# Two-layer cross-attention decoder with mixture-of-experts and a shared expert

A Trainium2 kernel in raw Bass, and a series of changes to it. Each change is traced through the code, then its result is given.

The kernel runs two decoder layers over 32 row blocks, taken as 16 pairs; each layer has layernorm, 16-head cross-attention, routing and a mixture of experts, and layer 1 adds a shared expert. TensorE makes all matrix products and transposes in eight PSUM banks, ScalarE moves PSUM to SBUF and computes exponentials and gates, VectorE does softmax statistics, layernorm, residuals and routing, and GpSimd masks keys, normalises probabilities and gathers expert rows by indirect DMA. Each engine has its own unrolled ends and a `Fori` loop over pairs or expert turns. Named counting semaphores order every transfer between engines, and `drain` or a self-wait orders dependent VectorE instructions. Buffers such as `sc`, `k1m`, `v1m` and `yin` have two slots, freed by the reader's count.

## The inputs

The reference program's inputs, by name, type and shape:

~~~text
x: float32 [32, 128, 128]
ctx_1024: float32 [32, 77, 128]
mask_SxS2_ik0: int32 [128, 77]
L0_xattn_Wq: float32 [128, 1024]
L0_xattn_bq: float32 [1024]
L0_xattn_Wk: float32 [128, 1024]
L0_xattn_bk: float32 [1024]
L0_xattn_Wv: float32 [128, 1024]
L0_xattn_bv: float32 [1024]
L0_xattn_Wo: float32 [1024, 128]
L0_xattn_bo: float32 [128]
L0_ffn_gate_w: float32 [8, 128]
L0_ffn_gate_up_w: float32 [8, 1024, 128]
L0_ffn_down_w: float32 [8, 128, 512]
L1_xattn_Wq: float32 [128, 128]
L1_xattn_bq: float32 [128]
L1_xattn_Wk: float32 [128, 128]
L1_xattn_bk: float32 [128]
L1_xattn_Wv: float32 [128, 128]
L1_xattn_bv: float32 [128]
L1_xattn_Wo: float32 [128, 128]
L1_xattn_bo: float32 [128]
L1_ffn_router_w: float32 [16, 128]
L1_ffn_gate_up_proj: float32 [16, 128, 256]
L1_ffn_down_proj: float32 [16, 128, 128]
L1_ffn_shared_gate_w: float32 [512, 128]
L1_ffn_shared_up_w: float32 [512, 128]
L1_ffn_shared_down_w: float32 [128, 512]
~~~

## The kernel

This version passes the check below. Parts that the changes do not touch are left out, as marked.

~~~python
from contextlib import ExitStack
import concourse.bass as bass
from concourse import mybir
F32 = mybir.dt.float32
I32 = mybir.dt.int32
BF16 = mybir.dt.bfloat16
ALU = mybir.AluOpType
ACT = mybir.ActivationFunctionType
AX_X = mybir.AxisListType.X
P = 128
NB = 32
SK = 77
D = 128
PAIRS = NB // 2
NH = 16
DK0 = 64
DK1 = D // NH
C0 = NH * DK0 // P
NE0 = 8
NE1 = 16
SF = 512
GROUP = 4
HALF_HEADS = NH // 2
EPS = 1e-5
SMALL_LOADS = 11
TURN = 8
HALF = TURN // 2
SCALE = 8
RL = 400
EARLY = 5
VALUE_BANKS = ((7, 3), (4, 5))
KEY_GROUPS = ((0, 3, 5), (3, 6, 6), (6, 8, 3))
RSQRT_MAGIC = float(0x5F3759DF)
TB = 3
def statistics(dve, srcs, scratch):
    n = len(srcs)
    stats, mv, v, h, y, t = scratch
    for k in range(n):
        dve.bn_stats(stats[:, k, :], srcs[k])
    dve.drain()
    for k in range(n):
        dve.bn_aggr(mv[:, k, :], stats[:, k, :])
    dve.drain()
    dve.tensor_scalar(v[:, 0:n], mv[:, 0:n, 1], EPS, None, ALU.add)
    dve.drain()
def layernorm(dve, srcs, dsts, scratch, before_write=()):
    n = len(srcs)
    stats, mv, v, h, y, t = scratch
    dve.tensor_scalar(h[:, 0:n], v[:, 0:n], -0.5, None, ALU.mult)
    dve.tensor_scalar(y[:, 0:n].bitcast(I32), v[:, 0:n].bitcast(I32), -0.5, RSQRT_MAGIC, ALU.mult, ALU.add)
    for _ in range(3):
        dve.drain()
        dve.tensor_tensor(t[:, 0:n], y[:, 0:n], y[:, 0:n], ALU.mult)
        dve.drain()
        dve.tensor_tensor(t[:, 0:n], t[:, 0:n], h[:, 0:n], ALU.mult)
        dve.drain()
        dve.scalar_tensor_tensor(out=y[:, 0:n], in0=t[:, 0:n], scalar=1.5, in1=y[:, 0:n], op0=ALU.add, op1=ALU.mult)
    dve.drain()
    for wait in before_write:
        dve.wait_ge(*wait)
    for k in range(n):
        last = dve.tensor_scalar(dsts[k], srcs[k], mv[:, k, 0:1], y[:, k:k + 1], ALU.subtract, ALU.mult)
    return last
def past(j, n):
    return not isinstance(j, int) or j >= n
class Experts:
    def __init__(self, nc, ctx, name, ne, slots, width, per_step):
# ... lines 68 to 73 left out
        def sem(what):
            return ctx.enter_context(nc.semaphore(f"{name}_{what}"))
        def sb(what, shape, dt=F32):
            return ctx.enter_context(nc.sbuf_tensor(f"{name}_{what}", shape, dt))
# ... lines 78 to 90 left out
def build(nc, a, out, stages="ABCD"):
    with ExitStack() as ctx:
        def sb(name, shape, dt=F32):
            return ctx.enter_context(nc.sbuf_tensor(name, shape, dt))
        def sem(name):
            return ctx.enter_context(nc.semaphore(name))
        ps = ctx.enter_context(nc.psum_tensor("ps", [P, 8, 512], F32))
# ... lines 98 to 126 left out
        xrows = nc.dram_tensor("xrows", (L0.tiles * P, D), F32, kind="Internal").ap()
        yrows = nc.dram_tensor("yrows", (L0.tiles * P, D), F32, kind="Internal").ap()
# ... lines 129 to 164 left out
        xrows1 = nc.dram_tensor("xrows1", (L1.tiles * P, D), F32, kind="Internal").ap()
        yrows1 = nc.dram_tensor("yrows1", (L1.tiles * P, D), F32, kind="Internal").ap()
# ... lines 167 to 195 left out
        yin_loaded = [sem(f"yin_loaded{s}") for s in range(2)]
        comb_part, comb_done = sem("comb_part"), sem("comb_done")
        zeros_set, pair_place_ready = sem("zeros_set"), sem("pair_place_ready")
        ld_small, ld_moe1 = sem("ld_small"), sem("ld_moe1")
        mask_step, v1z = sem("mask_step"), sem("v1m_zeroed")
        c = {k: sem("c_" + k) for k in (
            "xh", "xt", "xt_moved", "q", "q_moved", "k", "k_moved", "k_masked", "v", "v_moved", "v_spread", "s", "max", "sub",
            "exp", "sum", "rinv", "p", "t", "pt", "ot", "ot_moved", "wo", "wo_part", "x", "rl", "rl_moved", "stored")}
        top_exp, rows_scaled = sem("top_exp"), sem("rows_scaled")
        sh = {k: sem("sh_" + k) for k in ("gate", "up", "act", "h", "down", "added")}
        y1_loaded, final_done = [sem(f"y1_loaded{g}") for g in range(NB // GROUP)], sem("final_done")
        block = ctx.enter_context(nc.Block())
        @block.sync
        def _(sp):
# ... lines 210 to 238 left out
            with sp.Fori(0, PAIRS) as i:
                sp.wait_ge(xh_done, i + 3)
                sp.dma_start(rows_all[:, bass.ds(2 * i, 2), :], xf[:, :, :]).then_inc(xf_stored, 16)
            def move_tiles(L, xrows, yrows):
                def tiles_of(rows, g):
                    return rows[bass.ds(g * HALF * P, HALF * P), :].rearrange("(t p) d -> p t d", p=P)
                def load(g, h):
                    sp.dma_start(xg[:, h * HALF:(h + 1) * HALF, :], tiles_of(xrows, g)).then_inc(L.rows_loaded[h], 16)
                def body(i, last=False):
                    for h in range(2):
                        g = 2 * i + h
                        if not last:
                            sp.wait_ge(L.tx_ready, L.steps // 2 * (g + 1))
                            load(g + 2, h)
                        sp.wait_ge(L.y_done, L.steps // 2 * (g + 1))
                        sp.dma_start(tiles_of(yrows, g), ysb[:, h * HALF:(h + 1) * HALF, :]).then_inc(L.rows_stored[h], 16)
# ... lines 255 to 279 left out
        def _(pool):
# ... lines 281 to 310 left out
            def copy_contexts1(i):
                nc.gpsimd.tensor_copy(cpair[:, :], ctxT[:, bass.ds(i * 2 * SK, 2 * SK)]).then_inc(cp_ready, 1)
            def mask_keys(b, i, s):
                pool.wait_ge(c["k_moved"], i + 1)
                if not (isinstance(b, int) and b < 2):
                    pool.wait_ge(c["s"], b - 1)
                nc.gpsimd.tensor_tensor(k1m[:, s, :].rearrange("p (h k) -> p h k", h=NH),
                                        k1T[:, s * SK:(s + 1) * SK].unsqueeze(1).broadcast_to([P, NH, SK]),
                                        head_rows[:, :].unsqueeze(2).broadcast_to([P, NH, SK]), ALU.mult).then_inc(c["k_masked"], 1)
            def spread_values(b, i, s):
                if not (isinstance(b, int) and b < 2):
                    pool.wait_ge(c["ot"], b - 1)
                pool.wait_ge(c["v_moved"], i + 1)
                flat = v1m[:, s, :, :].rearrange("p h d -> p (h d)")
                blocks = bass.AP(flat.tensor, flat.offset, [list(flat.ap[0]), [D + DK1, NH], [1, DK1]])
                nc.gpsimd.tensor_tensor(blocks, v1[:, s, :].rearrange("p (h d) -> p h d", h=NH),
                                        bv1[:, :].rearrange("p (h d) -> p h d", h=NH), ALU.add).then_inc(c["v_spread"], 1)
            def normalise1(b, s):
                pool.wait_ge(c["rinv"], b + 1)
                for k in range(2):
                    p = sc[:, s, k * HALF_HEADS * SK:(k + 1) * HALF_HEADS * SK].rearrange("p (h k) -> p h k", h=HALF_HEADS)
                    nc.gpsimd.tensor_tensor(p, p, rinv[:, s, k * HALF_HEADS:(k + 1) * HALF_HEADS].unsqueeze(2)
                                            .broadcast_to([P, HALF_HEADS, SK]), ALU.mult).then_inc(c["p"], 1)
            def fetch_results(i, s):
                if not (isinstance(i, int) and i == 0):
                    pool.wait_ge(comb_done, 2 * i + s - 1)
                copied = 2 * i + s + 1 if isinstance(i, int) else pool.to_reg(2 * i + s + 1)
                nc.gpsimd.tensor_copy(pair_place[:, s, :].unsqueeze(1),
                                      L0.place[:, :].rearrange("p (k b) -> p b k", k=2)[:, bass.ds(2 * i + s, 1), :]
                                      ).then_inc(pair_place_ready, 1)
                pool.wait_ge(L0.rows_stored[0], 16 * L0.tiles // TURN)
                pool.wait_ge(pair_place_ready, copied)
                for k in range(2):
                    nc.gpsimd.indirect_dma_start(yin[:, s, k, :], None, yrows,
                                                 bass.IndirectOffsetOnAxis(pair_place[:, s, k:k + 1], 0)).then_inc(yin_loaded[s], 16)
            for h in range(2):
                pool.wait_ge(L0.rows_stored[h], 16 * L0.tiles // TURN)
# ... lines 348 to 360 left out
            fetch_results(2, 0)
            fetch_results(2, 1)
            normalise1(0, 0)
            spread_values(1, 0, 1)
            def body1(i, last=False, fetch=True, copy=True):
                b0, b1 = 2 * i, 2 * i + 1
                if fetch:
                    fetch_results(i + 3, 0)
                if not last:
                    mask_keys(b0 + 2, i + 1, 0)
                normalise1(b1, 1)
                if fetch:
                    fetch_results(i + 3, 1)
                if copy:
                    pool.wait_ge(c["v"], i + 2)
                    copy_contexts1(i + 2)
                if not last:
                    mask_keys(b1 + 2, i + 1, 1)
                    spread_values(b0 + 2, i + 1, 0)
                    normalise1(b0 + 2, 0)
                    spread_values(b1 + 2, i + 1, 1)
            body1(0)
            with pool.Fori(1, PAIRS - 3) as i:
                body1(i)
            body1(PAIRS - 3, fetch=False)
            body1(PAIRS - 2, fetch=False, copy=False)
# ... lines 387 to 390 left out
            for b in range(NB):
                nc.gpsimd.indirect_dma_start(y1[:, b, :], None, yrows1, bass.IndirectOffsetOnAxis(L1.place[:, b:b + 1], 0)
                                             ).then_inc(y1_loaded[b // GROUP], 16)
        @block.scalar
        def _(act):
            def move_xT(turn, lo=0, hi=4):
                act.wait_ge(xt_ready, turn + 1)
                nc.scalar.copy(xT[:, lo * P:hi * P], ps[:, 4, lo * P:hi * P]).then_inc(xt_done, 1)
            def move_q(i):
                for n, bank in enumerate((7, 5, 6, 7)):
                    act.wait_ge(q_ready, 4 * i + n + 1)
                    for c in (2 * n, 2 * n + 1):
                        last = nc.scalar.activation(qT[:, c, :], ps[:, bank, (c % 2) * 256:(c % 2) * 256 + 256], ACT.Identity,
                                                    bias=bq0[:, c:c + 1])
                    last.then_inc(q_done, 1)
            def move_v(b, s, parts=(0, 1)):
                if not (isinstance(b, int) and b < 2):
                    act.wait_ge(ot_ready, 2 * b - 2)
                for n in parts:
                    bank = VALUE_BANKS[s][n]
                    act.wait_ge(v_ready, 2 * b + n + 1)
                    nc.scalar.copy(vv[:, s, n * 512:(n + 1) * 512], ps[0:SK, bank, :]).then_inc(v_done, 1)
            def move_pT(b, g):
                act.wait_ge(t_ready, 4 * b + g + 1)
                nc.scalar.copy(pT[:, g, :], ps[0:SK, TB + g % 2, :]).then_inc(pt_done, 1)
            def move_oT(b, half):
                act.wait_ge(ot_ready, 2 * b + half + 1)
                if not (isinstance(b, int) and b == 0) and half == 0:
                    act.wait_ge(wo_ready, b)
                nc.scalar.copy(oT[:, 4 * half:4 * half + 4, :].rearrange("p c q -> p (c q)"), ps[:, 5 + half, :]).then_inc(ot_done, 1)
            def exponentials(b, s):
                act.wait_ge(sub_done, b + 1)
                nc.scalar.activation(sc[:, s, :], sc[:, s, :], ACT.Exp, scale=float(DK0) ** -0.5).then_inc(exp_done, 1)
            def body(i, first=False, last=False):
                b0, b1 = 2 * i, 2 * i + 1
                move_pT(b0, 0)
                move_pT(b0, 1)
                move_pT(b0, 2)
                move_oT(b0, 0)
                move_pT(b0, 3)
                move_oT(b0, 1)
                move_xT(i + 1, 2 if last else 0, 2 if first else 4)
                exponentials(b1, 1)
                if not last:
                    move_q(i + 1)
                move_pT(b1, 0)
                move_pT(b1, 1)
                if not last:
                    move_v(b0 + 2, 0, (0,))
                move_pT(b1, 2)
                move_oT(b1, 0)
                move_pT(b1, 3)
                if not last:
                    exponentials(b0 + 2, 0)
                move_oT(b1, 1)
                if not last:
                    move_v(b0 + 2, 0, (1,))
                    move_v(b1 + 2, 1)
            act.wait_ge(ld["wq"], 32)
            move_xT(0, 0, 2)
            move_q(0)
            move_v(0, 0)
            exponentials(0, 0)
            move_v(1, 1)
            body(0, first=True)
            with act.Fori(1, PAIRS - 1) as i:
                body(i)
            body(PAIRS - 1, last=True)
            move_xT(PAIRS + 1, 2, 4)
            def experts(L, func):
                m, w = L.per_step, L.per_step * L.width
                half = w // 2
                def move_xT(j, s):
                    act.wait_ge(L.tx_ready, j + 1)
                    if past(j, 2):
                        act.wait_ge(L.up_ready, j - 1)
                    nc.scalar.copy(xgT[:, s, 0:m * P], ps[:, 4, 0:m * P]).then_inc(L.tx_done, 1)
                def gate(j, s):
                    act.wait_ge(L.gate_ready, j + 1)
                    if past(j, 2):
                        act.wait_ge(L.h_done, j - 1)
                    nc.scalar.activation(gact[:, s, 0:w], ps[:, 2 * s, 0:w], func).then_inc(L.act_done, 1)
                def move_hT(j, s):
                    act.wait_ge(L.th_ready, j + 1)
                    if past(j, 2):
                        act.wait_ge(L.y_ready, j - 1)
                    nc.scalar.copy(hT[:, s, half:w], ps[:, 6, 0:half]).then_inc(L.th_done[1], 1)
                def move_y(j, t, i):
                    act.wait_ge(L.y_ready, j + 1)
                    if t * m % HALF == 0 and past(i, 1):
                        act.wait_ge(L.rows_stored[t * m // HALF], 16 * i)
                    nc.scalar.copy(ysb[:, t * m:(t + 1) * m, :], ps[:, 7, 0:m * D].rearrange("p (t d) -> p t d", d=D)).then_inc(L.y_done, 1)
                def body(i, first=False, last=False):
                    for t in range(L.steps):
                        j = L.steps * i + t
                        gate(j, t % 2)
                        if not (first and t == 0):
                            move_hT(j - 1, (t - 1) % 2)
                        if not (last and t == L.steps - 1):
                            move_xT(j + 1, (t + 1) % 2)
                        if t:
                            move_y(j - 1, t - 1, i)
                        elif not first:
                            move_y(j - 1, L.steps - 1, i - 1)
# ... lines 495 to 505 left out
            def move1(ready, count, dst, src, done, bias=None):
                act.wait_ge(ready, count)
                if bias is None:
                    nc.scalar.copy(dst, src).then_inc(done, 1)
                else:
                    nc.scalar.activation(dst, src, ACT.Identity, bias=bias).then_inc(done, 1)
            def move_xT1(turn, inputs=True, results=True):
                lo, hi = 0 if inputs else 2, 4 if results else 2
                act.wait_ge(c["xt"], turn + 1)
                if results:
                    nc.scalar.copy(xT_all[:, bass.ds((turn - 3) * 2 * P, 2 * P)], ps[:, 4, 2 * P:4 * P])
                nc.scalar.copy(xT[:, lo * P:hi * P], ps[:, 4, lo * P:hi * P]).then_inc(c["xt_moved"], 1)
            def move_logits1(i):
                move1(c["rl"], i + 1, logits1[:, bass.ds(2 * i, 2), :], ps[:, 5, RL:RL + 2 * NE1].rearrange("p (b e) -> p b e", e=NE1),
                      c["rl_moved"])
            def move_q1(i):
                move1(c["q"], i + 1, q1T, ps[:, 5, 0:2 * P], c["q_moved"], b1[:, 0:1])
            def move_k1(i):
                if not (isinstance(i, int) and i == 0):
                    act.wait_ge(c["k_masked"], 2 * i)
                move1(c["k"], i + 1, k1T, ps[:, 6, 0:2 * SK], c["k_moved"], b1[:, 1:2])
            def move_v1(i):
                if not (isinstance(i, int) and i == 0):
                    act.wait_ge(c["v_spread"], 2 * i)
                move1(c["v"], i + 1, v1[:, :, :].rearrange("p s d -> p (s d)"), ps[0:SK, 6, 0:2 * D], c["v_moved"])
            def move_pT1(b, g):
                move1(c["t"], 4 * b + g + 1, pT[:, g, :], ps[0:SK, TB + g % 2, :], c["pt"])
            def exponentials1(b, s):
                act.wait_ge(c["sub"], b + 1)
                nc.scalar.activation(sc[:, s, :], sc[:, s, :], ACT.Exp, scale=float(DK1) ** -0.5).then_inc(c["exp"], 1)
            def move_oT1(b, bank):
                if not (isinstance(b, int) and b == 0):
                    act.wait_ge(c["wo"], b)
                move1(c["ot"], b + 1, o1T, ps[:, bank, 0:P], c["ot_moved"])
            def body1(i, results=True, last=False):
                b0, b1_ = 2 * i, 2 * i + 1
                move_pT1(b0, 0)
                move_pT1(b0, 1)
                if not last:
                    move_k1(i + 1)
                move_pT1(b0, 2)
                exponentials1(b1_, 1)
                move_pT1(b0, 3)
                move_oT1(b0, 5)
                move_xT1(i + 1, inputs=not last, results=results)
                if not last:
                    move_v1(i + 1)
                    move_q1(i + 1)
                if results:
                    move_logits1(i - 2)
                move_pT1(b1_, 0)
                move_pT1(b1_, 1)
                move_pT1(b1_, 2)
                move_pT1(b1_, 3)
                if not last:
                    exponentials1(b0 + 2, 0)
                move_oT1(b1_, 6)
            move_k1(0)
            move_xT1(0, results=False)
# ... lines 565 to 567 left out
            body1(0, results=False)
            body1(1, results=False)
            with act.Fori(2, PAIRS - 1) as i:
                body1(i)
            body1(PAIRS - 1, last=True)
            for i in (PAIRS - 2, PAIRS - 1):
                move_xT1(i + 3, inputs=False)
                move_logits1(i)
            act.wait_ge(L1.step, 1)
            nc.scalar.activation(rt_small[:, 3, 0:NB], rt_small[:, 0, 0:NB], ACT.Exp, scale=-1.0).then_inc(top_exp, 1)
            def shared(g):
                for k in range(4):
                    s = k % 2
                    act.wait_ge(sh["gate"], 4 * g + k + 1)
                    if not (isinstance(g, int) and g == 0 and k < 2):
                        act.wait_ge(sh["h"], 4 * g + k - 1)
                    nc.scalar.activation(shared_gate[:, s, :], ps[:, 2 * s, :], ACT.Silu).then_inc(sh["act"], 1)
            shared(0)
            with act.Fori(1, EARLY) as g:
                shared(g)
            act.wait_ge(sh["down"], EARLY)
            experts(L1, ACT.Silu)
            with act.Fori(EARLY, NB // GROUP) as g:
                shared(g)
        @block.vector
        def _(dve):
            def row_of(b):
                return x_res[:, bass.ds(b, 1), :].rearrange("p o d -> p (o d)")
            def norm_rows(turn, inputs=True, results=True, second=False):
# ... lines 597 to 602 left out
                    dsts += [xf[:, s, :] for s in range(2)]
                free = []
                if not (isinstance(turn, int) and turn == 0):
                    free.append((xt_ready, turn))
                if results and not second:
                    free.append((xf_stored, 16 * (turn - 2)))
                statistics(dve, rows, ln_a)
                layernorm(dve, rows, dsts, ln_a, free).then_inc(xh_done, 1)
            def move_logits(i):
                nc.vector.tensor_copy(logits0[:, bass.ds(2 * i, 2), :], ps[:, 4, 0:2 * NE0].rearrange("p (b e) -> p b e", e=NE0)
                                      ).then_inc(rl_done, 1)
            def move_k(i, parts=(0, 1, 2)):
                for n in parts:
                    c0, c1, bank = KEY_GROUPS[n]
# ... lines 617 to 625 left out
            def subtract_max(b, s):
# ... lines 627 to 631 left out
                nc.vector.tensor_reduce(smax[:, s, 0:12].rearrange("p (a h) -> p a h", a=2), lo, AX_X, ALU.max)
                nc.vector.tensor_reduce(smax[:, s, 12:16], hi, AX_X, ALU.max).then_inc(max_done, 1)
                dve.wait_ge(max_done, b + 1)
                d = sc[:, s, :].rearrange("p (h k) -> p h k", h=NH)
# ... lines 636 to 651 left out
            def body(i, first=False, second=False, last=False):
                b0, b1 = 2 * i, 2 * i + 1
                if not first:
                    dve.drain()
                norm_rows(i + 1, inputs=not last, results=not first, second=second)
                subtract_max(b1, 1)
                residual(b0)
                if not last:
                    move_k(i + 1, (0, 1))
                sums(b1, 1)
                if not last:
                    move_k(i + 1, (2,))
                if not first:
                    dve.wait_ge(rl_ready, i)
                    move_logits(i - 1)
                if not last:
                    subtract_max(b0 + 2, 0)
                    sums(b0 + 2, 0)
                residual(b1)
# ... lines 671 to 695 left out
            def route(L, logits, first_expert):
# ... lines 697 to 774 left out
                then(nc.vector.tensor_reduce(expert, past, AX_X, ALU.add))
                nc.vector.tensor_scalar(L.weights_at[:, :], expert, float(ne - 1), float(L.width), ALU.min, ALU.mult).then_inc(L.tiles_ready, 1)
            def experts(L):
                w = L.per_step * L.width
                half = w // 2
                def multiply(j, s):
                    dve.wait_ge(L.act_done, j + 1)
                    dve.wait_ge(L.up_ready, j + 1)
                    if past(j, 2):
                        dve.wait_ge(L.th_ready, j - 1)
                    nc.vector.tensor_tensor(hmul[:, s, 0:w], ps[:, 2 * s + 1, 0:w], gact[:, s, 0:w], ALU.mult).then_inc(L.h_done, 1)
                def move_hT(j, s):
                    dve.wait_ge(L.th_ready, j + 1)
                    if past(j, 2):
                        dve.wait_ge(L.y_ready, j - 1)
                    nc.vector.tensor_copy(hT[:, s, 0:half], ps[:, 5, 0:half]).then_inc(L.th_done[0], 1)
                def body(i, first=False):
                    for t in range(L.steps):
                        j = L.steps * i + t
                        if not (first and t == 0):
                            move_hT(j - 1, (t - 1) % 2)
                        multiply(j, t % 2)
                body(0, first=True)
                with dve.Fori(1, L.tiles // TURN) as i:
                    body(i)
                move_hT(L.tiles // L.per_step - 1, 1)
            dve.wait_ge(rl_done, PAIRS)
            dve.wait_ge(ld_small, 16 * SMALL_LOADS)
            dve.wait_ge(ones_set, 1)
            nc.vector.tensor_scalar(ne_small[:, 3, :], iota[:, 0:NH], -1.0, float(NE0), ALU.mult, ALU.add).then_inc(order_set, 1)
            dve.wait_ge(order_set, 1)
            dve.wait_ge(t_ready, 4 * NB)
            route(L0, logits0[:, :, :], ne_small[:, 3, 0:NE0])
            experts(L0)
            def combine(i):
                rows = [row_of(2 * i + s) for s in range(2)]
                for s in range(2):
                    dve.wait_ge(yin_loaded[s], 32 * (i + 1))
                    nc.vector.scalar_tensor_tensor(out=rows[s], in0=yin[:, s, 0, :], scalar=topw[:, 0, bass.ds(2 * i + s, 1)], in1=rows[s],
                                                   op0=ALU.mult, op1=ALU.add).then_inc(comb_part, 1)
                for s in range(2):
                    dve.wait_ge(comb_part, 2 * i + s + 1)
                    nc.vector.scalar_tensor_tensor(out=rows[s], in0=yin[:, s, 1, :], scalar=topw[:, 1, bass.ds(2 * i + s, 1)], in1=rows[s],
                                                   op0=ALU.mult, op1=ALU.add).then_inc(comb_done, 1)
                dve.drain()
            def rows_to_norm(turn, inputs, results):
                return [row_of(2 * turn + s) for s in range(2) if inputs] + [row_of(2 * turn - 6 + s) for s in range(2) if results]
            def norm_rows1(turn, inputs=True, results=True):
                dsts = [xh[:, s, :] for s in range(2) if inputs] + [xf[:, s, :] for s in range(2) if results]
                free = []
                if past(turn, 1):
                    free.append((c["xt"], turn))
                if results and past(turn, 4):
                    free.append((c["stored"], 16 * (turn - 3)))
                layernorm(dve, rows_to_norm(turn, inputs, results), dsts, ln_a, free).then_inc(c["xh"], 1)
            def subtract_max1(b, s):
                dve.wait_ge(c["s"], b + 1)
                if not (isinstance(b, int) and b < 2):
                    dve.wait_ge(c["t"], 4 * b - 4)
                lo = ps[:, 0:2, 0:6 * SK].rearrange("p a (h k) -> p a h k", h=6)
                hi = ps[:, 2, 0:4 * SK].rearrange("p (h k) -> p h k", h=4)
                nc.vector.tensor_reduce(smax[:, s, 0:12].rearrange("p (a h) -> p a h", a=2), lo, AX_X, ALU.max)
                nc.vector.tensor_reduce(smax[:, s, 12:16], hi, AX_X, ALU.max).then_inc(c["max"], 1)
                dve.wait_ge(c["max"], b + 1)
                d = sc[:, s, :].rearrange("p (h k) -> p h k", h=NH)
                for k, n in enumerate((6, 6, 4)):
                    last = nc.vector.tensor_tensor(d[:, 6 * k:6 * k + n, :], ps[:, k, 0:n * SK].rearrange("p (h k) -> p h k", h=n),
                                                   smax[:, s, 6 * k:6 * k + n].unsqueeze(2).broadcast_to([P, n, SK]), ALU.subtract)
                last.then_inc(c["sub"], 1)
            def sums1(b, s):
                dve.wait_ge(c["exp"], b + 1)
                nc.vector.tensor_reduce(ssum[:, s, :], sc[:, s, :].rearrange("p (h k) -> p h k", h=NH), AX_X, ALU.add).then_inc(c["sum"], 1)
                dve.wait_ge(c["sum"], b + 1)
                nc.vector.reciprocal(rinv[:, s, :], ssum[:, s, :]).then_inc(c["rinv"], 1)
            def residual1(b):
                row = row_of(b)
                nc.vector.tensor_tensor(row, row, bo1[:, :], ALU.add).then_inc(c["wo_part"], 1)
                dve.wait_ge(c["wo"], b + 1)
                dve.wait_ge(c["wo_part"], b + 1)
                nc.vector.tensor_tensor(row, ps[:, 7, 0:D], row, ALU.add).then_inc(c["x"], 1)
            def body1(i, inputs=True, results=True, more=True, last=False):
                b0, b1_ = 2 * i, 2 * i + 1
                subtract_max1(b1_, 1)
                if past(i, 1):
                    residual1(b0 - 1)
                dve.drain()
                statistics(dve, rows_to_norm(i + 2, inputs, results), ln_a)
                sums1(b1_, 1)
                residual1(b0)
                norm_rows1(i + 2, inputs=inputs, results=results)
                if not last:
                    subtract_max1(b0 + 2, 0)
                    if more:
                        combine(i + 3)
                    sums1(b0 + 2, 0)
            dve.wait_ge(ld_small, 16 * SMALL_LOADS)
            nc.vector.tensor_scalar(mask_add[:, :], mask_in[:, :], 0.0, -3e38, ALU.is_equal, ALU.mult).then_inc(mask_step, 1)
            nc.vector.tensor_copy(ident_bf[:, :], ident[:, :])
            dve.wait_ge(mask_step, 1)
            nc.vector.tensor_copy(mask_heads[:, :, :], mask_add[:, :].unsqueeze(1).broadcast_to([P, 6, SK]))
            none_left = rt_small[:, 0, 0:1]
            nc.vector.tensor_reduce(none_left, mask_add[:, :], AX_X, ALU.max).then_inc(mask_step, 1)
            dve.wait_ge(mask_step, 2)
            nc.vector.tensor_scalar(none_left, none_left, 10.0, None, ALU.mult).then_inc(mask_step, 1)
            dve.wait_ge(mask_step, 3)
            nc.vector.tensor_tensor(none_left, none_left, none_left, ALU.subtract).then_inc(mask_step, 1)
            dve.wait_ge(mask_step, 4)
            nc.vector.tensor_scalar(bo1[:, :], bo1[:, :], none_left, None, ALU.add).then_inc(mask_step, 1)
            dve.wait_ge(mask_step, 5)
            for i in range(2):
                combine(i)
                statistics(dve, rows_to_norm(i, True, False), ln_a)
                norm_rows1(i, results=False)
            subtract_max1(0, 0)
            combine(2)
            sums1(0, 0)
            body1(0, results=False)
            body1(1)
            with dve.Fori(2, PAIRS - 3) as i:
                body1(i)
            body1(PAIRS - 3, more=False)
            body1(PAIRS - 2, inputs=False, more=False)
            body1(PAIRS - 1, inputs=False, last=True)
            residual1(NB - 1)
            dve.drain()
            statistics(dve, rows_to_norm(PAIRS + 2, False, True), ln_a)
            norm_rows1(PAIRS + 2, inputs=False)
            dve.wait_ge(c["rl_moved"], PAIRS)
            dve.wait_ge(c["t"], 4 * NB)
            nc.vector.tensor_scalar(ne_small[:, 3, :], iota[:, 0:NH], -1.0, float(NE1), ALU.mult, ALU.add).then_inc(order_set, 1)
            dve.wait_ge(order_set, 2)
            dve.wait_ge(c["stored"], 16 * PAIRS)
            route(L1, logits1[:, :, :], ne_small[:, 3, 0:NE1])
            def shared(g):
                for k in range(4):
                    s = k % 2
                    dve.wait_ge(sh["act"], 4 * g + k + 1)
                    dve.wait_ge(sh["up"], 4 * g + k + 1)
                    if k == 0 and past(g, 1):
                        dve.wait_ge(sh["down"], g)
                    nc.vector.tensor_tensor(shared_h[:, k, :], ps[:, 2 * s + 1, :], shared_gate[:, s, :], ALU.mult).then_inc(sh["h"], 1)
                dve.wait_ge(sh["down"], g + 1)
                rows = x_res[:, bass.ds(GROUP * g, GROUP), :]
                nc.vector.tensor_tensor(rows, ps[:, 4, :].rearrange("p (b d) -> p b d", d=D), rows, ALU.add).then_inc(sh["added"], 1)
            shared(0)
            with dve.Fori(1, EARLY) as g:
# ... lines 921 to 924 left out
            for g in range(NB // GROUP):
                dve.wait_ge(y1_loaded[g], 16 * GROUP)
                dve.wait_ge(sh["added"], g + 1)
                rows = x_res[:, g * GROUP:(g + 1) * GROUP, :]
                nc.vector.tensor_tensor(rows, rows, y1[:, g * GROUP:(g + 1) * GROUP, :],
                                        ALU.add).then_inc(final_done, 1)
        @block.tensor
        def _(pe):
            def turn_rows(turn, inputs=True, results=True):
                pe.wait_ge(xh_done, turn + 1)
                for k in range(0 if inputs else 2, 4 if results else 2):
                    mm = nc.tensor.transpose(ps[:, 4, k * P:(k + 1) * P], (xh if k < 2 else xf)[:, k % 2, :], ident[:, :])
# ... lines 937 to 1017 left out
            def body(i, first=False, last=False):
                b0, b1 = 2 * i, 2 * i + 1
                if not first:
                    project(b0 - 1, (v_done, 4 * i + 1))
                attend_begin(b0, 0, [(v_done, 4 * i + 3)])
                scores(b1, 1, i, range(0, C0 // 2))
                pe.wait_ge(v_done, 4 * i + 4)
                attend_middle(b0, 0)
                scores(b1, 1, i, range(C0 // 2, C0))
                attend_end(b0, 0)
                turn_rows(i + 1, inputs=not last, results=not first)
                project(b0, (wo_done, b0) if not first else (bias_added, 1))
                if not last:
                    keys(i + 1, (pt_done, 4 * b0 + 3))
                    queries(i + 1, [(wo_done, b0 + 1), (k_done, 3 * i + 4), (k_done, 3 * i + 5), (q_done, 4 * i + 5)])
                if not first:
                    router_logits(i - 1, i + 1)
                if not last:
                    scores(b0 + 2, 0, i + 1)
                banks_free = [] if last else [(k_done, 3 * i + 6), (q_done, 4 * i + 8)]
                if not first:
                    banks_free.append((rl_done, i))
                attend_begin(b1, 1, banks_free)
                if not last:
                    value_half(0, 0, (q_done, 4 * i + 8))
                attend_middle(b1, 1)
                if not last:
                    value_half(0, 1, (pt_done, 4 * b1 + 3))
                attend_end(b1, 1)
                if not last:
                    value_half(1, 0, (pt_done, 4 * b1 + 4))
                    value_half(1, 1, (ot_done, 2 * b1 + 1))
                else:
                    project(b1, (wo_done, b1))
# ... lines 1052 to 1077 left out
            def ranks(L):
                pe.wait_ge(L.mask_ready, 1)
                n = NB * L.ne
                nc.tensor.matmul(ps[:, 6, 0:n], tri, hold_mask[:, 0:n], start=True, stop=True).then_inc(L.rank_ready, 1)
                nc.tensor.matmul(ps[:, 7, 0:n], ones[:, :], hold_mask[:, 0:n], start=True, stop=True).then_inc(L.rank_ready, 1)
# ... lines 1083 to 1121 left out
                def body(i, first=False, last=False):
                    at = None if first else weights_at(L.steps * i - 1)
                    next_at = weights_at(L.steps * i)
                    for t in range(L.steps):
                        j, s = L.steps * i + t, t % 2
                        last_at, at = at, next_at
                        pe.wait_ge(L.tx_done, j + 1)
                        if past(j, 2):
                            pe.wait_ge(L.h_done, j - 1)
                        product(j, s, 2 * s, gate_w, at, L.gate_ready)
                        if not (first and t == 0):
                            turn_hidden(j - 1, 1 - s)
                        product(j, s, 2 * s + 1, up_w, at, L.up_ready)
                        if t < L.steps - 1:
                            next_at = weights_at(j + 1)
                            turn_rows(j + 1, t + 1, i)
                        elif not last:
                            turn_rows(j + 1, 0, i + 1)
                        if not (first and t == 0):
                            down(j - 1, 1 - s, last_at)
                    return at
# ... lines 1143 to 1213 left out
            def router_logits1(i):
                pe.wait_ge(c["xt_moved"], i + 4)
                for s in range(2):
                    mm = nc.tensor.matmul(ps[:, 5, RL + s * NE1:RL + (s + 1) * NE1], xfT[:, s * P:(s + 1) * P], gw1[:, :],
                                          start=True, stop=True)
                mm.then_inc(c["rl"], 1)
            def body1(i, first=False, results=True, last=False):
                b0, b1_ = 2 * i, 2 * i + 1
                scores1(b1_, 1)
                pe.wait_ge(c["xt_moved"], i + 1)
                attend1_begin(b0, 0)
                if not first:
                    project1(b0 - 1)
                if not last:
                    pe.wait_ge(*((c["v_moved"], 1) if first else (c["ot_moved"], b0)))
                    keys1(i + 1)
                attend1(b0, 0, 5)
                turn_rows1(i + 1, inputs=not last, results=results)
                project1(b0)
                if not last:
                    values1(i + 1)
                if results:
                    router_logits1(i - 2)
                if not last:
                    queries1(i + 1)
                pe.wait_ge(c["xt_moved"], i + 2)
                attend1_begin(b1_, 1)
                if not last:
                    pe.wait_ge(c["q_moved"], i + 2)
                    scores1(b0 + 2, 0)
                    pe.wait_ge(c["v_moved"], i + 2)
                attend1(b1_, 1, 6)
            pe.wait_ge(L0.y_done, L0.tiles)
# ... lines 1247 to 1250 left out
            values1(0)
            pe.wait_ge(c["q_moved"], 1)
            pe.wait_ge(mask_step, 2)
            scores1(0, 0)
# ... lines 1255 to 1259 left out
            project1(NB - 1)
            for i in (PAIRS - 2, PAIRS - 1):
                turn_rows1(i + 3, inputs=False)
                router_logits1(i)
            ranks(L1)
            pe.wait_ge(ld_moe1, 16 * 5)
            def shared_up(g, k, first=False):
                rows = xT_all[:, bass.ds(g * GROUP * P, GROUP * P)]
                s = k % 2
                if not (first and k < 2):
                    pe.wait_ge(sh["h"], 4 * g + k - 1)
                nc.tensor.matmul(ps[:, 2 * s, :], shg[:, k * P:(k + 1) * P], rows, start=True, stop=True).then_inc(sh["gate"], 1)
                nc.tensor.matmul(ps[:, 2 * s + 1, :], shu[:, k * P:(k + 1) * P], rows, start=True, stop=True).then_inc(sh["up"], 1)
            def shared(g, first=False, last=False):
                for k in range(1, 4):
                    shared_up(g, k, first=first)
                if not last:
                    shared_up(g + 1, 0)
                pe.wait_ge(sh["h"], 4 * g + 4)
                if past(g, 1):
                    pe.wait_ge(sh["added"], g)
                for t in range(GROUP):
                    for k in range(4):
                        mm = nc.tensor.matmul(ps[:, 4, t * D:(t + 1) * D], shared_h[:, k, t * P:(t + 1) * P], shd[:, k * D:(k + 1) * D],
                                              start=k == 0, stop=k == 3)
                mm.then_inc(sh["down"], 1)
            pe.wait_ge(c["xt_moved"], PAIRS + 3)
            shared_up(0, 0, first=True)
            shared(0, first=True)
            with pe.Fori(1, EARLY - 1) as g:
                shared(g)
            shared(EARLY - 1, last=True)
            pe.wait_ge(sh["added"], EARLY)
            experts(L1, gu1, dn1)
            pe.wait_ge(L1.tx_done, L1.tiles // L1.per_step)
            pe.wait_ge(L1.h_done, L1.tiles // L1.per_step)
            shared_up(EARLY, 0)
            with pe.Fori(EARLY, NB // GROUP - 1) as g:
                shared(g)
            shared(NB // GROUP - 1, last=True)
def lay_out(inputs):
    import numpy as np
    d = {k: np.asarray(v) for k, v in inputs.items()}
    iota = np.broadcast_to(np.arange(P, dtype=np.float32), (P, P))
    consts = np.concatenate([iota, np.triu(np.ones((P, P), np.float32), 1)], 1)
    turned = lambda w: np.ascontiguousarray(np.asarray(w).T)
# ... lines 1306 to 1324 left out
def kernel(**inputs):
# ... lines 1326 to 1329 left out
    args = {n: nc.dram_tensor(f"in_{n}", v.shape, mybir.dt.from_np(v.dtype), kind="ExternalInput").ap() for n, v in arrays.items()}
    out = nc.dram_tensor("out_x", (NB, P, D), F32, kind="ExternalOutput").ap()
# ... lines 1332 to 1335 left out
~~~

## The check

Each version is built for the chip and then run in the instruction-level simulator with its race detector on. The run must end, and the outputs must be finite and agree with the reference within bounds. A version can fail by a data race (a PSUM bank conflict among them), a semaphore race, a deadlock, NaN or inf, wrong values, a read of memory that it has not written, or a refusal by the build. The simulator fills memory that was never written with NaN and refuses most reads of bytes that still belong to an earlier tile.

## Change 1, to the kernel above

~~~diff
--- before.py
+++ after.py
@@ -32,7 +32,7 @@
 KEY_GROUPS = ((0, 3, 5), (3, 6, 6), (6, 8, 3))
 RSQRT_MAGIC = float(0x5F3759DF)
 TB = 3
-def statistics(dve, srcs, scratch):
+def layernorm(dve, srcs, dsts, scratch, before_write=()):
     n = len(srcs)
     stats, mv, v, h, y, t = scratch
     for k in range(n):
@@ -43,16 +43,16 @@
     dve.drain()
     dve.tensor_scalar(v[:, 0:n], mv[:, 0:n, 1], EPS, None, ALU.add)
     dve.drain()
-def layernorm(dve, srcs, dsts, scratch, before_write=()):
-    n = len(srcs)
-    stats, mv, v, h, y, t = scratch
     dve.tensor_scalar(h[:, 0:n], v[:, 0:n], -0.5, None, ALU.mult)
     dve.tensor_scalar(y[:, 0:n].bitcast(I32), v[:, 0:n].bitcast(I32), -0.5, RSQRT_MAGIC, ALU.mult, ALU.add)
     for _ in range(3):
         dve.drain()
-        dve.tensor_tensor(t[:, 0:n], y[:, 0:n], y[:, 0:n], ALU.mult)
-        dve.drain()
-        dve.tensor_tensor(t[:, 0:n], t[:, 0:n], h[:, 0:n], ALU.mult)
+        if n == 1:
+            dve.scalar_tensor_tensor(out=t[:, 0:1], in0=y[:, 0:1], scalar=y[:, 0:1], in1=h[:, 0:1], op0=ALU.mult, op1=ALU.mult)
+        else:
+            dve.tensor_tensor(t[:, 0:n], y[:, 0:n], y[:, 0:n], ALU.mult)
+            dve.drain()
+            dve.tensor_tensor(t[:, 0:n], t[:, 0:n], h[:, 0:n], ALU.mult)
         dve.drain()
         dve.scalar_tensor_tensor(out=y[:, 0:n], in0=t[:, 0:n], scalar=1.5, in1=y[:, 0:n], op0=ALU.add, op1=ALU.mult)
     dve.drain()
@@ -364,19 +364,19 @@
             spread_values(1, 0, 1)
             def body1(i, last=False, fetch=True, copy=True):
                 b0, b1 = 2 * i, 2 * i + 1
-                if fetch:
-                    fetch_results(i + 3, 0)
                 if not last:
                     mask_keys(b0 + 2, i + 1, 0)
+                    mask_keys(b1 + 2, i + 1, 1)
                 normalise1(b1, 1)
-                if fetch:
-                    fetch_results(i + 3, 1)
                 if copy:
                     pool.wait_ge(c["v"], i + 2)
                     copy_contexts1(i + 2)
                 if not last:
-                    mask_keys(b1 + 2, i + 1, 1)
                     spread_values(b0 + 2, i + 1, 0)
+                if fetch:
+                    fetch_results(i + 3, 0)
+                    fetch_results(i + 3, 1)
+                if not last:
                     normalise1(b0 + 2, 0)
                     spread_values(b1 + 2, i + 1, 1)
             body1(0)
@@ -606,7 +606,6 @@
                     free.append((xt_ready, turn))
                 if results and not second:
                     free.append((xf_stored, 16 * (turn - 2)))
-                statistics(dve, rows, ln_a)
                 layernorm(dve, rows, dsts, ln_a, free).then_inc(xh_done, 1)
             def move_logits(i):
                 nc.vector.tensor_copy(logits0[:, bass.ds(2 * i, 2), :], ps[:, 4, 0:2 * NE0].rearrange("p (b e) -> p b e", e=NE0)
@@ -817,16 +816,19 @@
                     nc.vector.scalar_tensor_tensor(out=rows[s], in0=yin[:, s, 1, :], scalar=topw[:, 1, bass.ds(2 * i + s, 1)], in1=rows[s],
                                                    op0=ALU.mult, op1=ALU.add).then_inc(comb_done, 1)
                 dve.drain()
-            def rows_to_norm(turn, inputs, results):
-                return [row_of(2 * turn + s) for s in range(2) if inputs] + [row_of(2 * turn - 6 + s) for s in range(2) if results]
             def norm_rows1(turn, inputs=True, results=True):
-                dsts = [xh[:, s, :] for s in range(2) if inputs] + [xf[:, s, :] for s in range(2) if results]
-                free = []
+                rows, dsts, free = [], [], []
+                if inputs:
+                    rows += [row_of(2 * turn + s) for s in range(2)]
+                    dsts += [xh[:, s, :] for s in range(2)]
+                if results:
+                    rows += [row_of(2 * turn - 6 + s) for s in range(2)]
+                    dsts += [xf[:, s, :] for s in range(2)]
                 if past(turn, 1):
                     free.append((c["xt"], turn))
                 if results and past(turn, 4):
                     free.append((c["stored"], 16 * (turn - 3)))
-                layernorm(dve, rows_to_norm(turn, inputs, results), dsts, ln_a, free).then_inc(c["xh"], 1)
+                layernorm(dve, rows, dsts, ln_a, free).then_inc(c["xh"], 1)
             def subtract_max1(b, s):
                 dve.wait_ge(c["s"], b + 1)
                 if not (isinstance(b, int) and b < 2):
@@ -852,20 +854,18 @@
                 dve.wait_ge(c["wo"], b + 1)
                 dve.wait_ge(c["wo_part"], b + 1)
                 nc.vector.tensor_tensor(row, ps[:, 7, 0:D], row, ALU.add).then_inc(c["x"], 1)
-            def body1(i, inputs=True, results=True, more=True, last=False):
+            def body1(i, inputs=True, results=True, last=False):
                 b0, b1_ = 2 * i, 2 * i + 1
+                if inputs:
+                    combine(i + 2)
                 subtract_max1(b1_, 1)
                 if past(i, 1):
                     residual1(b0 - 1)
-                dve.drain()
-                statistics(dve, rows_to_norm(i + 2, inputs, results), ln_a)
                 sums1(b1_, 1)
                 residual1(b0)
                 norm_rows1(i + 2, inputs=inputs, results=results)
                 if not last:
                     subtract_max1(b0 + 2, 0)
-                    if more:
-                        combine(i + 3)
                     sums1(b0 + 2, 0)
             dve.wait_ge(ld_small, 16 * SMALL_LOADS)
             nc.vector.tensor_scalar(mask_add[:, :], mask_in[:, :], 0.0, -3e38, ALU.is_equal, ALU.mult).then_inc(mask_step, 1)
@@ -883,21 +883,17 @@
             dve.wait_ge(mask_step, 5)
             for i in range(2):
                 combine(i)
-                statistics(dve, rows_to_norm(i, True, False), ln_a)
                 norm_rows1(i, results=False)
             subtract_max1(0, 0)
-            combine(2)
             sums1(0, 0)
             body1(0, results=False)
             body1(1)
-            with dve.Fori(2, PAIRS - 3) as i:
+            with dve.Fori(2, PAIRS - 2) as i:
                 body1(i)
-            body1(PAIRS - 3, more=False)
-            body1(PAIRS - 2, inputs=False, more=False)
+            body1(PAIRS - 2, inputs=False)
             body1(PAIRS - 1, inputs=False, last=True)
             residual1(NB - 1)
             dve.drain()
-            statistics(dve, rows_to_norm(PAIRS + 2, False, True), ln_a)
             norm_rows1(PAIRS + 2, inputs=False)
             dve.wait_ge(c["rl_moved"], PAIRS)
             dve.wait_ge(c["t"], 4 * NB)
~~~

The change folds `statistics` into `layernorm` with an `n == 1` branch, moves `combine` to the head of VectorE's `body1`, and regroups GpSimd's `mask_keys` and `fetch_results`. Two things are to be checked: whether rows written by `residual1` have landed before `bn_stats` reads them, and whether the waits on `comb_done` and `yin_loaded` can all be met in the new order.

`norm_rows1(i + 2)` reads rows 2i - 2, 2i - 1, 2i + 4 and 2i + 5. Row 2i - 1 is written by `residual1(b0 - 1)` of the same turn. `sums1(b1_, 1)` queues a `tensor_reduce` behind it and stops at `dve.wait_ge(c["sum"], b + 1)`; on VectorE's FIFO queue that count covers the row. Row 2i - 2 is a turn older. `combine(i + 2)` writes the other two and ends in `dve.drain()`. Only `residual1(b0)`, on row 2i, may be in flight, and `bn_stats` does not read that row. After the loop a drain follows `residual1(NB - 1)`. Here n is 2 or 4, so the new branch is unused.

`combine(i + 2)` needs `yin_loaded[s]` at 32(i + 3), from `fetch_results(i + 2, s)`, issued in GpSimd's `body1(i - 1)` or before `body1(0)`. `fetch_results(i + 3, s)` waits for `comb_done` at 2i + 5 and 2i + 6, raised by `combine(i + 2)` at the head of VectorE's `body1(i)`.

Ahead of it GpSimd needs `c["k_moved"]` i + 2, `c["rinv"]` 2i + 2, `c["s"]` 2i + 2, `c["v"]` i + 2, `c["ot"]` 2i + 1 and `c["v_moved"]` i + 2, all raised in the other engines' `body1(i)`. Sixteen combines meet sixteen fetch pairs.

Verdict: it passes the check.

Result: the version passed the check.

## Change 2, to the kernel above

~~~diff
--- before.py
+++ after.py
@@ -403,11 +403,10 @@
                         last = nc.scalar.activation(qT[:, c, :], ps[:, bank, (c % 2) * 256:(c % 2) * 256 + 256], ACT.Identity,
                                                     bias=bq0[:, c:c + 1])
                     last.then_inc(q_done, 1)
-            def move_v(b, s, parts=(0, 1)):
+            def move_v(b, s, banks):
                 if not (isinstance(b, int) and b < 2):
                     act.wait_ge(ot_ready, 2 * b - 2)
-                for n in parts:
-                    bank = VALUE_BANKS[s][n]
+                for n, bank in enumerate(banks):
                     act.wait_ge(v_ready, 2 * b + n + 1)
                     nc.scalar.copy(vv[:, s, n * 512:(n + 1) * 512], ps[0:SK, bank, :]).then_inc(v_done, 1)
             def move_pT(b, g):
@@ -435,8 +434,6 @@
                     move_q(i + 1)
                 move_pT(b1, 0)
                 move_pT(b1, 1)
-                if not last:
-                    move_v(b0 + 2, 0, (0,))
                 move_pT(b1, 2)
                 move_oT(b1, 0)
                 move_pT(b1, 3)
@@ -444,14 +441,14 @@
                     exponentials(b0 + 2, 0)
                 move_oT(b1, 1)
                 if not last:
-                    move_v(b0 + 2, 0, (1,))
-                    move_v(b1 + 2, 1)
+                    move_v(b0 + 2, 0, (7, 3))
+                    move_v(b1 + 2, 1, (4, 5))
             act.wait_ge(ld["wq"], 32)
             move_xT(0, 0, 2)
             move_q(0)
-            move_v(0, 0)
+            move_v(0, 0, (7, 3))
             exponentials(0, 0)
-            move_v(1, 1)
+            move_v(1, 1, (4, 5))
             body(0, first=True)
             with act.Fori(1, PAIRS - 1) as i:
                 body(i)
~~~

The change passes `move_v` its banks and makes ScalarE copy all value halves for the next pair after `move_oT(b1, 1)`, rather than one of them earlier. Two things are to be checked: whether banks 7 and 3 keep their value halves until the later copies read them, and whether TensorE can reach every `v_ready` increment without first needing a `v_done` that now comes later.

The copies for the next pair run in the order of banks 7, 3, 4, 5 and raise `v_done` from 4i + 5 to 4i + 8 in ScalarE's `body(i)`. TensorE's next turn opens with `project(b0 - 1, (v_done, 4 * i + 1))`, which there means 4i + 5, the copy of bank 7. `attend_begin` then gets `(v_done, 4 * i + 3)`, now 4i + 7, which covers banks 3 and 4 before new transposes. In `body(i)` itself bank 3 last holds transpose group 2 of `b1`, and `value_half(0, 1, (pt_done, 4 * b1 + 3))` waits for its copy. Both banks therefore keep their halves.

In `body(i)` TensorE asks for `v_done` at 4i + 1, 4i + 3 and 4i + 4, all raised in ScalarE's previous turn or, for i = 0, before `body(0)`. The `value_half` calls wait for `q_done` 4i + 8, `pt_done` 4·b1 + 3 and 4·b1 + 4, and `ot_done` 2·b1 + 1. ScalarE raises these in `move_q(i + 1)`, `move_pT(b1, 2)`, `move_pT(b1, 3)` and `move_oT(b1, 0)`, each ahead of the delayed `move_v`.

The first wait on a delayed copy, 4i + 5, stands after all four `value_half` calls, so `v_ready` reaches 4i + 8 without it.

Verdict: it passes the check.

Result: the version passed the check.

## Change 3, to the kernel above

~~~diff
--- before.py
+++ after.py
@@ -50,9 +50,12 @@
     dve.tensor_scalar(y[:, 0:n].bitcast(I32), v[:, 0:n].bitcast(I32), -0.5, RSQRT_MAGIC, ALU.mult, ALU.add)
     for _ in range(3):
         dve.drain()
-        dve.tensor_tensor(t[:, 0:n], y[:, 0:n], y[:, 0:n], ALU.mult)
-        dve.drain()
-        dve.tensor_tensor(t[:, 0:n], t[:, 0:n], h[:, 0:n], ALU.mult)
+        if n == 1:
+            dve.scalar_tensor_tensor(out=t[:, 0:1], in0=y[:, 0:1], scalar=y[:, 0:1], in1=h[:, 0:1], op0=ALU.mult, op1=ALU.mult)
+        else:
+            dve.tensor_tensor(t[:, 0:n], y[:, 0:n], y[:, 0:n], ALU.mult)
+            dve.drain()
+            dve.tensor_tensor(t[:, 0:n], t[:, 0:n], h[:, 0:n], ALU.mult)
         dve.drain()
         dve.scalar_tensor_tensor(out=y[:, 0:n], in0=t[:, 0:n], scalar=1.5, in1=y[:, 0:n], op0=ALU.add, op1=ALU.mult)
     dve.drain()
@@ -364,19 +367,19 @@
             spread_values(1, 0, 1)
             def body1(i, last=False, fetch=True, copy=True):
                 b0, b1 = 2 * i, 2 * i + 1
-                if fetch:
-                    fetch_results(i + 3, 0)
                 if not last:
                     mask_keys(b0 + 2, i + 1, 0)
+                    mask_keys(b1 + 2, i + 1, 1)
                 normalise1(b1, 1)
-                if fetch:
-                    fetch_results(i + 3, 1)
                 if copy:
                     pool.wait_ge(c["v"], i + 2)
                     copy_contexts1(i + 2)
                 if not last:
-                    mask_keys(b1 + 2, i + 1, 1)
                     spread_values(b0 + 2, i + 1, 0)
+                if fetch:
+                    fetch_results(i + 3, 0)
+                    fetch_results(i + 3, 1)
+                if not last:
                     normalise1(b0 + 2, 0)
                     spread_values(b1 + 2, i + 1, 1)
             body1(0)
~~~

The change adds an `n == 1` branch to `layernorm` and, in GpSimd's `body1`, groups both `mask_keys` calls first and moves both `fetch_results` calls after `spread_values(b0 + 2, i + 1, 0)`. Two things are to be checked: whether `combine(i + 3)` can get its `yin_loaded` counts without a cycle of waits, and whether `k1m` slot 1 is free when the earlier `mask_keys` writes it.

`combine(i + 3)` in VectorE's `body1(i)` needs `yin_loaded[s]` at 32(i + 4), so GpSimd must reach `fetch_results(i + 3, s)` in its own `body1(i)`. Those calls wait for `comb_done` at 2i + 5 and 2i + 6, raised by `combine(i + 2)` one VectorE turn earlier, or by `combine(2)` before `body1(0)`. Ahead of them now stands `normalise1(b1, 1)`, which needs `c["rinv"]` at 2i + 2 from `sums1(b1_, 1)`; VectorE issues that before `combine(i + 3)`. `spread_values(b0 + 2, i + 1, 0)` needs `c["ot"]` at 2i + 1 and `c["v_moved"]` at i + 2, from `attend1(b0, 0, 5)` and `move_v1(i + 1)` of the same turn. `normalise1(b0 + 2, 0)`, which needs the later `sums1(b0 + 2, 0)`, comes after both fetches, so no cycle forms.

`mask_keys(b1 + 2, i + 1, 1)` overwrites `k1m` slot 1, last read by the scores of block 2i + 1. It waits for `c["s"]` at b - 1 = 2i + 2, exactly that block's count, and TensorE issues `scores1(b1_, 1)` first in `body1(i)`. The two masks keep their order, so `c["k_masked"]` still counts 2i + 3, then 2i + 4.

`rows_to_norm` returns 2 or 4 rows, so `n == 1` is unused in layer 1.

Verdict: it passes the check.

Result: the version passed the check.
